# A change to a kernel

A Trainium2 kernel in raw Bass for eight cores. Each change is traced through the code before it is run; then its result is given, and at the end why.

## The inputs

From the reference program:

~~~python
kernel_name = 'mk_metaformer_d1_conv_nchw384_898b98'
~~~

The reference program's inputs, by name, type and shape, before any split over the cores:

~~~text
x: float32 [4, 384, 64, 64]
L0_conv_ln_w: float32 [96]
L0_conv_ln_b: float32 [96]
L0_conv_w_qkv: float32 [128, 96]
L0_conv_bn1_g: float32 [128]
L0_conv_bn1_b: float32 [128]
L0_conv_bn1_m: float32 [128]
L0_conv_bn1_v: float32 [128]
L0_conv_w_proj: float32 [384, 384]
L0_conv_bn2_g: float32 [384]
L0_conv_bn2_b: float32 [384]
L0_conv_bn2_m: float32 [384]
L0_conv_bn2_v: float32 [384]
L0_ffn_c_fc_1: float32 [1536, 32]
L0_ffn_c_fc_2: float32 [1, 12]
L0_ffn_c_proj_1: float32 [32, 1536]
L0_ffn_c_proj_2: float32 [12, 1]
~~~

## The kernel

This version passes the check below. Parts that the changes do not touch are left out, as marked.

~~~python
from contextlib import ExitStack
from itertools import chain
import numpy as np
import concourse.bass as bass
from concourse import mybir
F32, F16, BF16 = mybir.dt.float32, mybir.dt.float16, mybir.dt.bfloat16
ALU = mybir.AluOpType
ACT = mybir.ActivationFunctionType
AX = mybir.AxisListType
ds = bass.ds
B, C, H, W = 4, 384, 64, 64
N = H * W
# ... lines 13 to 15 left out
P = 128
PD, QK = 96, 16
QKV = 2 * QK + PD
KT = C // P
CH = 512
NCH = N // CH
NG = OWN // CH
TPC = CH // P
SKIP = C - PD
NT = N // P
DFF, DR, DB = 1536, 32, 12
JT = DFF // P
NSTK = 6 * QK
NROW = NSTK + 3
VP = 2 * PD + 2
# ... lines 31 to 34 left out
RING = 4
LN_IN_EPS, LN_ATTN_EPS, LN_FFN_EPS, BN_EPS = 1e-6, 1e-5, 1e-5, 1e-5
F16_TOP = 2.0 ** 14
SKIP_SCALE = 2.0 ** 9
# ... lines 39 to 41 left out
SCALE = QK ** -0.5
# ... lines 43 to 47 left out
NMX = TPC * NCH
LEAD = 3
SKIP_AT = (1, 3, 4, 7)
assert len(SKIP_AT) == NG
MAX_AT = [2, 0, 3, 3, 2, 2, 0, 3, 3, 3, 1, 0, 3, 3, 2, 2]
MAX_ROWS_AT = 11
FINISH_AT = (3, 5, 8, 13, 14)
LAST_FINISH_AT = (3, 5, 8, 10, 11)
# ... lines 56 to 62 stand in the diff
assert sum(PRODUCTS_AHEAD) + sum(PRODUCTS_AT) == (NG - 1) * TPC * TERMS
DOWN_AFTER, Z_COPY_AFTER, Z_TURN_AFTER, LAST_TURN_AT = 6, 15, 19, (8, 10, 11)
EARLY_TURNS = {0: (0, 0, 5), 1: (0, 1, 4), 2: (0, 2, 5), 3: (1, 0, 4), 4: (1, 1, 5), 5: (1, 2, 4)}
EARLY_PRODUCTS, PRODUCTS_FROM = 6, 6
EARLY_OUT = (8, 9, 11, 12)
NORMALISE_AT, SPLIT_AT = 13, 15
WP_SCALED_AT, WP_HIGH_AT, WP_LOW_AT = (0, 4), (0, 8), (2, 13)
# ... lines 70 to 72 left out
Z_BANK = 3
TILE_BANKS = (4, 5, 7)
TURN_BANK = 6
Z_AT = CH // 2
# ... lines 77 to 90 left out
def build(nc, A):
    ctx = ExitStack()
    with ctx:
        def sb(name, shape, dt=F32):
            return ctx.enter_context(nc.sbuf_tensor(name, shape, dt))
        def sem(name):
            return ctx.enter_context(nc.semaphore(name))
# ... lines 98 to 104 left out
        bias_qkv = sb("bias_qkv", [P, QKV])
        wp_hi = sb("wp_hi", [P, KT, C], F16)
        wp_lo = sb("wp_lo", [P, KT, C], F16)
        wp_raw = sb("wp_raw", [P, KT, C])
        fc_raw = sb("fc_raw", [P, DFF])
        fc1 = sb("fc1", [3 * DR, DFF], F16)
        p1t = sb("p1t", [P, JT, DR])
        p2_row = sb("p2_row", [P, C])
        sum_parts = sb("sum_parts", [P, DR])
        fold = sb("fold", [P, C])
        gelu_scale = sb("gelu_scale", [P, 1])
        binv_row = sb("binv_row", [P, C])
        shift_row = sb("shift_row", [P, C])
# ... lines 118 to 123 left out
        xm_hi = sb("xm_hi", [P, NG * TPC, C], F16)
        xm_lo = sb("xm_lo", [P, NG * TPC, C], F16)
        xtok = sb("xtok", [P, NCH, TPC, C])
        wide = sb("wide", [P, N])
        xch = wide[0:PD, :]
        cent = wide[:, 0:TPC * C].rearrange("p (t c) -> p t c", t=TPC)
        xc = [half_kb.bitcast(F16).rearrange("p (k a n) -> p k a n", k=KT, a=2)
              for half_kb in (wide[:, TPC * C:2 * TPC * C], fc_raw[:, :])]
        zs = wide[:, 3072:3584]
        pool32 = sb("pool32", [P, 8192])
        p32 = pool32[:, 0:RING * UW].rearrange("p (r n) -> p r n", r=RING)
        p_hi = pool32[:, 4096:6144].bitcast(F16).rearrange("p (r n) -> p r n", r=RING)
        p_lo = pool32[:, 6144:8192].bitcast(F16).rearrange("p (r n) -> p r n", r=RING)
        gel = pool32[:, 0:JT * CH].rearrange("p (j n) -> p j n", j=JT)
        spread = pool32[:, JT * CH:JT * CH + TPC * C].rearrange("p (t c) -> p t c", t=TPC)
        skip = sb("skip", [P, 2, TPC, SKIP])
        qkvf = sb("qkvf", [P, 2, TPC, QKV])
        qkf = sb("qkf", [P, 2, TPC, 2 * QK])
        rest = sb("rest", [P, 2, TPC, 2 * QK])
        parts = sb("parts", [P, 2, TPC, 3, 2 * QK], BF16)
        stk = sb("stk", [P, 2, TPC, 2 * P], BF16)
        bst = sb("bst", [P, 2, TPC, 2, 6])
        mv = sb("mv", [P, NCH, TPC, 2, 2])
        var = sb("var", [P, 2, 2, TPC])
# ... lines 148 to 153 stand in the diff
        nms = sb("nms", [P, TPC, 3], BF16)
        acs = sb("acs", [P, TPC, VP])
        attn = sb("attn", [P, TPC, PD])
        rsum = sb("rsum", [P, TPC])
        cst = sb("cst", [P, 2, TPC, 6])
        cmv = sb("cmv", [P, 2, TPC, 2])
        cvar = sb("cvar", [P, 2, TPC])
        crstd = sb("crstd", [P, 2, TPC])
        ur = sb("ur", [P, TPC, DR])
        uf = sb("uf", [P, 2, TPC, DR])
        us = sb("us", [P, 2, TPC, 3 * DR], F16)
        uc = sb("uc", [3 * DR, 2, CH], F16)
        ztok = sb("ztok", [P, 2, TPC, DR])
        raw_qkv = sb("raw_qkv", [P, PD])
        ln = sb("ln", [P, 2 * PD])
        bn1 = sb("bn1", [P, 4])
        bn2 = sb("bn2", [P, 2, KT])
        bvar = sb("bvar", [P, 4])
        binv = sb("binv", [P, 4])
        sc = sb("sc", [P, 16])
# ... lines 174 to 180 stand in the diff
        ps = ctx.enter_context(nc.psum_tensor("ps", [P, 8, 512], F32))
# ... lines 182 to 187 stand in the diff
        bn_var_ready = sem("bn_var_ready")
        w1_ready = sem("w1_ready")
        tau_ready = sem("tau_ready")
        tops_ready = sem("tops_ready")
        row_copied = sem("row_copied")
        wp_scaled = sem("wp_scaled")
        wp_high = sem("wp_high")
        fc_high = sem("fc_high")
        shift_step = sem("shift_step")
        mean_scaled = sem("mean_scaled")
# ... lines 198 to 201 left out
        qkv_loaded = sem("qkv_loaded")
        fc_ready = sem("fc_ready")
        x_arrived = [sem(f"x_arrived{j}") for j in range(NCH)]
# ... lines 205 to 208 left out
        a_skip = sem("a_skip")
        qkv_ready = sem("qkv_ready")
        qkv_scaled = sem("qkv_scaled")
        qk_biased = sem("qk_biased")
        qk_split = sem("qk_split")
        q_stacked = sem("q_stacked")
        k_stacked = sem("k_stacked")
        stk_turned = sem("stk_turned")
        stk_copied = sem("stk_copied")
        skip_f = sem("skip_f")
# ... lines 219 to 223 left out
        exp_done = sem("exp_done")
        high_act = sem("high_act")
        high_dve = sem("high_dve")
        low_dve = sem("low_dve")
# ... lines 228 to 259 left out
        stored = sem("stored")
        xtok_v = A["xtok"].rearrange("(t p) c -> p t c", p=P)
        out_v = A["out"].rearrange("(t p) c -> p t c", p=P)
        block = ctx.enter_context(nc.Block())
        @block.sync
        def _(sp):
# ... lines 266 to 277 stand in the diff
                if RESULTS_DVE[q]:
                    sp.wait_ge(out_dve, sum(len(r) for r in RESULTS_DVE[:q + 1]))
                sp.dma_start(out_v[:, q * TPC:(q + 1) * TPC, :], xtok[:, q, :, :]).then_inc(stored, 16)
            dve_before, pool_before = (sum(len(r) for r in of[:NG - 1]) for of in (RESULTS_DVE, RESULTS_POOL))
            for t in LAST_STORES:
                if t in RESULTS_POOL[-1]:
                    sp.wait_ge(out_pool, pool_before + RESULTS_POOL[-1].index(t) + 1)
                else:
                    sp.wait_ge(out_dve, dve_before + RESULTS_DVE[-1].index(t) + 1)
                sp.dma_start(out_v[:, (NG - 1) * TPC + t, :], xtok[:, NG - 1, t, :]).then_inc(stored, 16)
            sp.wait_ge(stored, 16 * (NG - 1 + TPC))
        @block.tensor
        def _(pe):
# ... lines 291 to 295 left out
            def set_up_scales():
# ... lines 297 to 299 left out
                mm(ps[0:PD, SET_UP_BANK, 0:1], ident[:, 2 * QK:], sc[:, 3:4], start=True, stop=True)
# ... lines 301 to 304 left out
            def qkv_products(j):
                pe.wait_ge(x_arrived[j], 32)
                if j >= 2:
                    pe.wait_ge(qkv_scaled, j - 1)
                for t in range(TPC):
                    last = mm(ps[:, j % 2, t * QKV:(t + 1) * QKV], xch[:, j * CH + t * P:j * CH + (t + 1) * P], w_qkv[:, :],
                              start=True, stop=True)
                last.then_inc(qkv_ready, 1)
            def turn_stacks(j):
                pe.wait_ge(k_stacked, j + 1)
                if j < NG:
                    pe.wait_ge(q_stacked, j + 1)
# ... lines 317 to 319 left out
                for t in range(TPC):
                    last = pe.transpose(bk[0:NROW, t * P:(t + 1) * P], stk[:, j % 2, t, 0:NROW], ident_b[:, :])
                    if j < NG:
                        last = pe.transpose(bk[0:NSTK, CH + t * P:CH + (t + 1) * P], stk[:, j % 2, t, P:P + NSTK],
                                            ident_b[:, :])
                last.then_inc(stk_turned, 1)
            def max_tile(gq, g, idx):
                t, c = divmod(idx, NCH)
# ... lines 328 to 337 left out
            def max_rows(gq):
                pe.wait_ge(mx_free, gq * MXC + NMX + 1)
                pe.wait_ge(nm_step, (gq + 1) * 6)
                for t in range(TPC):
                    last = pe.transpose(bank16(4, BF16)[0:3, t * P:(t + 1) * P], nms[:, t, :], ident_b[:, :])
                last.then_inc(mx_ready, 1)
            def scores(gq, g, i):
# ... lines 345 to 348 left out
                for h in range(KPU):
                    kt = KPU * i + h
                    last = mm(ps[:, 2 * (i % 2) + h, :], ks[0:NROW, kt * P:(kt + 1) * P], qs[0:NROW, ds(g * CH, CH)],
                              start=True, stop=True)
                last.then_inc(st_ready, 1)
            def values(gq, i, between=None):
                if i in POOL_LOW:
                    pe.wait_ge(low_pool, (gq + 1) * len(POOL_LOW) + (POOL_LOW.index(i) + 1))
                else:
                    pe.wait_ge(low_dve, (gq + 1) * len(DVE_LOW) + (DVE_LOW.index(i) + 1))
                if i == 0 and gq >= 1:
                    pe.wait_ge(acs_ready, gq * 2)
                for h in range(KPU):
# ... lines 362 to 364 left out
                    for t in range(TPC):
# ... lines 366 to 369 left out
                        last = mm(acc[:, 0:PD + 1], p_lo[:, i % RING, at:at + P], vs[:, kt, 0:PD + 1],
                                  start=False, stop=(kt == NT - 1), skip_group_check=True)
                last.then_inc(pv_done, 1)
# ... lines 373 to 399 left out
            def turn_input(q, k, bank):
# ... lines 401 to 409 left out
                for part, src in ((0, xm_hi), (1, xm_lo)):
                    for t in range(TPC):
                        last = pe.transpose(bk[:, part * CH + t * P:part * CH + (t + 1) * P],
                                            src[:, q * TPC + t, k * P:(k + 1) * P], ident_h[:, :])
                last.then_inc(xt_ready, 1)
            def project(q):
                terms = [(part, k, w) for k in range(KT) for part, w in ((0, wp_hi), (0, wp_lo), (1, wp_hi))]
                for t in range(TPC):
                    bk = ps[:, tile_bank(q, t), 0:C]
                    for n, (part, k, w) in enumerate(terms):
# ... lines 420 to 431 left out
                        last = mm(bk, xc[q % 2][:, k, part, t * P:(t + 1) * P], w[:, k, :], start=(n == 0), stop=(n == TERMS - 1))
                        if n == TERMS - 1:
                            last.then_inc(y_ready, 1)
                        yield
            def turn_u(q):
# ... lines 437 to 439 left out
                for t in range(TPC):
                    last = pe.transpose(bank16(u_bank(q), F16)[0:3 * DR, t * P:(t + 1) * P], us[:, q % 2, t, :], ident_h[:, :])
                last.then_inc(ut_ready, 1)
            def up(q, j):
                n = q * JT + j
# ... lines 445 to 452 left out
            def down(q, r):
                pe.wait_ge(g_ready, q * JT + 4 * r + 4 + len(UP_BANKS))
                if r == 0 and q >= 1:
                    pe.wait_ge(z_copied, q)
                for c in range(4):
                    last = mm(ps[c * DR:(c + 1) * DR, Z_BANK, :], p1t[:, 4 * r + c, :], gel[:, 4 * r + c, :],
                              start=(r == 0), stop=(r == JT // 4 - 1), tile_position=(0, c * DR))
                last.then_inc(down_done, 1)
            def turn_z(q):
# ... lines 462 to 464 left out
                for t in range(TPC):
                    last = mm(ps[:, TURN_BANK, Z_AT + t * DR:Z_AT + (t + 1) * DR], zs[:, t * P:(t + 1) * P], sum_parts[:, :],
                              start=True, stop=True)
                last.then_inc(zt_ready, 1)
            def phase_c():
                products = chain(*(project(q) for q in range(1, NG)))
                for n in range(NG * JT + Z_TURN_AFTER - JT + 1):
                    q, j = divmod(n, JT)
# ... lines 473 to 478 left out
                    if n in LAST_TURN_AT:
                        turn_input(NG - 1, LAST_TURN_AT.index(n), TURN_BANK)
# ... lines 481 to 484 left out
                    if step == 0 and 0 <= done < NG * JT // 4:
                        down(*divmod(done, JT // 4))
                    if n >= Z_TURN_AFTER and (n - Z_TURN_AFTER) % JT == 0:
                        turn_z((n - Z_TURN_AFTER) // JT)
            def phase_b():
                pe.wait_ge(v_lo, NCH)
# ... lines 491 to 494 left out
                        max_tile(1, 1, idx)
                for g in range(NG):
                    group(g, g, min(2, NG - 1 - g))
            set_up_qkv()
            pe.wait_ge(w_qkv_ready, 1)
            qkv_products(0)
# ... lines 501 to 509 stand in the diff
                first_max_chunk(j)
            phase_b()
            phase_c()
# ... lines 513 to 536 stand in the diff
                s = j % 2
                act.wait_ge(qkv_ready, j + 1)
                act.wait_ge(a_rstd, j + 1)
                if j >= 2:
                    act.wait_ge(v_lo, j - 1)
                    act.wait_ge(qk_biased, 2 * (j - 1))
                for t in range(TPC):
                    last = act.activation(qkvf[:, s, t, :], ps[:, j % 2, t * QKV:(t + 1) * QKV], ACT.Copy,
                                          scale=rstd[:, j, 1, t:t + 1])
                last.then_inc(qkv_scaled, 1)
                act.wait_ge(qkv_scaled, j + 1)
# ... lines 548 to 554 stand in the diff
                    last = act.activation(skip[:, s, t, :], xtok[:, j, t, PD:C], ACT.Relu,
                                          bias=skip_b[:, s, t:t + 1], scale=skip_s[:, s, t:t + 1])
                last.then_inc(skip_f, 1)
                act.wait_ge(skip_f, j + 1)
                act.activation(xm_hi[:, ds(j * TPC, TPC), PD:C], skip[:, s, :, :], ACT.Copy).then_inc(skip_hi, 1)
            def stack_k(j):
                s = j % 2
                act.wait_ge(qk_split, 3 * (j + 1))
                if j >= 2:
                    act.wait_ge(stk_turned, j - 1)
                for lo, n in ((0, 3), (3, 2), (5, 1)):
# ... lines 566 to 571 stand in the diff
                last = act.activation(ks[0:NROW, ds(j * CH, CH)], src[0:NROW, 0:CH], ACT.Copy)
                if j < NG:
                    last = act.activation(qs[0:NSTK, ds(j * CH, CH)], src[0:NSTK, CH:2 * CH], ACT.Copy)
                last.then_inc(stk_copied, 1)
            def exponentials(gq, i):
                n = gq * NU + i
                scores = ps[:, 2 * (i % 2):2 * (i % 2) + 2, :]
# ... lines 579 to 584 left out
                if j in POOL_LOW:
                    act.wait_ge(low_pool, (gq + (1 if i >= RING else 0)) * len(POOL_LOW) + (POOL_LOW.index(j) + 1))
                else:
                    act.wait_ge(low_dve, (gq + (1 if i >= RING else 0)) * len(DVE_LOW) + (DVE_LOW.index(j) + 1))
                act.activation(p32[:, i % RING, :].rearrange("p (h n) -> p h n", h=KPU), scores, ACT.Exp,
                               scale=SCALE).then_inc(exp_done, 1)
            def group(g):
                for i in range(NU):
                    exponentials(g, i)
                    if (g, i) == WP_HIGH_AT:
                        act.wait_ge(wp_scaled, 1)
                        act.activation(wp_hi[:, :, :], wp_raw[:, :, :], ACT.Copy, scale=top[:, 5:6]).then_inc(wp_high, 1)
                    if (g, i) == FC_HIGH_AT:
                        act.activation(fc1[:, :], fc_raw[0:3 * DR, :], ACT.Copy, scale=top[0:3 * DR, 7:8]).then_inc(fc_high, 1)
            def gelu(q, j):
                n = q * JT + j
                act.wait_ge(h_ready, n + 1)
                if q >= 1 and j % 4 == 0:
                    act.wait_ge(down_done, (q - 1) * (JT // 4) + j // 4 + 1)
                act.activation(gel[:, j, :], ps[:, UP_BANKS[n % len(UP_BANKS)], :], ACT.Gelu, scale=gelu_scale[:, 0:1]).then_inc(g_ready, 1)
            def copy_z(q):
                act.wait_ge(down_done, (q + 1) * (JT // 4))
                if q >= 1:
                    act.wait_ge(zt_ready, q)
                act.activation(zs[:, :], ps[:, Z_BANK, :], ACT.Copy).then_inc(z_copied, 1)
            def copy_turned(q, k, bank):
                act.wait_ge(xt_ready, q * KT + k + 1)
                act.activation(xc[q % 2][:, k, :, :].rearrange("p a n -> p (a n)"), bank16(bank, F16),
                               ACT.Copy).then_inc(xt_copied, 1)
            def phase_c():
                for k in range(KT):
                    copy_turned(2, k, UP_BANKS[k])
                for n in range(NG * JT + Z_COPY_AFTER - JT + 1):
                    q, j = divmod(n, JT)
                    if q < NG:
                        gelu(q, j)
                    if n in LAST_TURN_AT:
                        copy_turned(NG - 1, LAST_TURN_AT.index(n), TURN_BANK)
                    if n >= Z_COPY_AFTER and (n - Z_COPY_AFTER) % JT == 0:
                        copy_z((n - Z_COPY_AFTER) // JT)
            def copy_row():
                act.wait_ge(set_pe, 2)
                act.activation(binv_row[:, :], ps[:, ROW_BANK, 0:C], ACT.Copy).then_inc(row_copied, 1)
            act.wait_ge(set_dve, 1)
            act.activation(table[:, :], ones[:, 0:1], ACT.Exp)
# ... lines 630 to 635 stand in the diff
                if j == NCH - 3:
# ... lines 637 to 643 stand in the diff
                group(g)
            act.activation(table[:, :], ones[:, 0:1], ACT.Gelu)
            phase_c()
        @block.vector
        def _(v):
            v.sem_inc(mx_free, 2)
            v.sem_inc(low_dve, len(DVE_LOW))
# ... lines 651 to 661 left out
            link(v.memset(stk[:, :, :, NSTK:NROW], 1.0))
            link(v.memset(vs[:, :, PD:PD + 1], 1.0))
            def center_qkv():
                v.wait_ge(qkv_loaded, 16 * N_QKV_LOADS)
                link(v.tensor_scalar(bvar[:, 0:1], bn1[:, 3:4], BN_EPS, None, ALU.add))
                v.sem_inc(bn_var_ready, 1)
                v.tensor_tensor(w1, raw_qkv[:, :], ln[:, 0:PD], ALU.mult)
                link(v.tensor_tensor(junk, raw_qkv[:, :], ln[:, PD:], ALU.mult))
                v.tensor_reduce(sc[:, 1:2], w1, AX.X, ALU.add)
                link(v.tensor_reduce(sc[:, 0:1], junk, AX.X, ALU.add))
                v.tensor_scalar(sc[:, 1:2], sc[:, 1:2], 1.0 / PD, None, ALU.mult)
# ... lines 673 to 675 left out
            def set_up_qkv():
                v.wait_ge(set_pool, 1)
                link(v.tensor_tensor(binv[:, 0:1], binv[:, 0:1], bn1[:, 0:1], ALU.mult))
                v.scalar_tensor_tensor(sc[:, 10:11], sc[:, 0:1], binv[:, 0:1], bn1[:, 1:2], ALU.mult, ALU.add)
                link(v.tensor_scalar(sc[:, 11:12], sc[:, 2:3], binv[:, 0:1], float(PD), ALU.mult, ALU.mult))
                link(v.tensor_reduce(sc[:, 3:4], sc[:, 10:12], AX.X, ALU.add, apply_absolute_value=True))
                link(v.tensor_scalar(sc[:, 3:4], sc[:, 3:4], TINY, 1.0 / F16_TOP, ALU.max, ALU.mult))
                link(v.memset(sc[0:2 * QK, 3:4], 1.0))
                link(v.reciprocal(sc[:, 5:6], sc[:, 3:4]))
                v.tensor_tensor(sc[:, 6:7], sc[:, 10:11], sc[:, 5:6], ALU.mult)
                link(v.tensor_scalar(w1, w1, binv[:, 0:1], sc[:, 5:6], ALU.mult, ALU.mult))
                link(v.tensor_scalar(diag[:, :], ident[:, :], sc[:, 6:7], None, ALU.mult))
                v.sem_inc(w1_ready, 1)
                moments(0)
                v.wait_ge(set_pe, 1)
                link(v.tensor_copy(w_qkv[:, :], ps[0:PD, SET_UP_BANK, 0:P]))
                v.sem_inc(w_qkv_ready, 1)
                input_variance(0)
# ... lines 694 to 700 stand in the diff
                                apply_absolute_value=True)
                v.tensor_reduce(tops[:, 1:2], raw_f, AX.X, ALU.max, apply_absolute_value=True)
                link(v.tensor_copy(tops[:, 3:4], sc[:, 3:4]))
                link(v.memset(tops[0:2 * QK, 3:4], 1.0 / SKIP_SCALE))
                v.wait_ge(set_pool, 2)
                link(v.tensor_tensor(binv[:, 1:4], binv[:, 1:4], bn2[:, 0, :], ALU.mult))
                v.tensor_reduce(tops[:, 2:3], binv[:, 1:4], AX.X, ALU.max, apply_absolute_value=True)
                for k in range(KT):
                    last = v.tensor_scalar(diag_bn[:, k, :], ident[:, :], binv[:, 1 + k:2 + k], None, ALU.mult)
                link(last)
                v.sem_inc(tau_ready, 1)
            def set_up_tops():
                link(v.memset(col_scale[:, :], 1.0 / SKIP_SCALE))
                v.wait_ge(set_pe, 2)
                link(v.tensor_copy(col_scale[0:PD, 0:1], ps[0:PD, SET_UP_BANK, 0:1]))
                link(v.tensor_reduce(sc[0:4, 13:14], ps[0:4, SET_UP_BANK, 8:8 + P], AX.X, ALU.max))
                link(v.tensor_scalar(diag_top, ident[0:4, 0:4], sc[0:4, 13:14], None, ALU.mult))
# ... lines 718 to 723 stand in the diff
                link(v.tensor_scalar(top[:, 6:7], top[:, 1:2], TINY, 1.0 / F16_TOP, ALU.max, ALU.mult))
                v.reciprocal(top[:, 5:6], top[:, 4:5])
                link(v.reciprocal(top[:, 7:8], top[:, 6:7]))
                v.sem_inc(set_up, 1)
            def late_set_up(at):
                if at == WP_SCALED_AT:
                    for k in range(KT):
                        last = v.scalar_tensor_tensor(wp_raw[:, k, :], wp_raw[:, k, :], col_scale[:, k:k + 1], binv_row[:, :],
                                                      ALU.mult, ALU.mult)
                    last.then_inc(wp_scaled, 1)
                if at == WP_LOW_AT:
                    v.wait_ge(wp_high, 1)
                    v.scalar_tensor_tensor(wp_lo[:, :, :], wp_raw[:, :, :], top[:, 5:6], wp_hi[:, :, :],
                                           ALU.mult, ALU.subtract).then_inc(wp_ready, 1)
                if at == FC_LOW_AT:
                    v.wait_ge(fc_high, 1)
                    v.scalar_tensor_tensor(fc1[DR:2 * DR, :], fc_raw[DR:2 * DR, :], top[DR:2 * DR, 7:8], fc1[DR:2 * DR, :],
                                           ALU.mult, ALU.subtract).then_inc(wp_ready, 1)
                if at == FOLD_AT:
                    link(v.tensor_reduce(sc[:, 7:8], fold[:, :], AX.X, ALU.max, apply_absolute_value=True))
                    link(v.tensor_scalar(sc[:, 8:9], sc[:, 7:8], TINY, 1.0 / U_SCALE, ALU.max, ALU.mult))
                    link(v.reciprocal(sc[:, 9:10], sc[:, 8:9]))
                    link(v.tensor_scalar(fold[:, :], fold[:, :], sc[:, 9:10], None, ALU.mult))
                    v.tensor_tensor(gelu_scale[:, :], top[:, 6:7], sc[:, 8:9], ALU.mult).then_inc(wp_ready, 1)
                if at == SHIFT_AT:
                    v.wait_ge(shift_step, 1)
                    v.wait_ge(skip_f, 1)
                    v.tensor_tensor(xtok[:, 0, :, :], xtok[:, 0, :, :],
                                    shift_row[:, :].unsqueeze(1).to_broadcast([P, TPC, C]), ALU.add).then_inc(residual_ready, 1)
            def sums(j):
# ... lines 754 to 757 left out
                for t in range(TPC):
                    v.bn_stats(bst[:, s, t, 0, :], xtok[:, j, t, 0:PD])
                    last = v.bn_stats(bst[:, s, t, 1, :], xtok[:, j, t, PD:C])
                last.then_inc(a_stat, 1)
            def moments(j):
# ... lines 763 to 765 left out
                for t in range(TPC):
                    v.bn_aggr(mv[:, j, t, 0, :], bst[:, s, t, :, :].rearrange("p a n -> p (a n)"))
                    last = v.bn_aggr(mv[:, j, t, 1, :], bst[:, s, t, 0, :])
                last.then_inc(a_stat, 1)
            def input_variance(j):
                v.wait_ge(a_stat, j * 2 + 2)
                if j >= 2:
                    v.wait_ge(a_rstd, j - 1)
                v.tensor_scalar(var[:, j % 2, 0, :], mv[:, j, :, 0, 1], LN_IN_EPS, None, ALU.add).then_inc(a_eps, 1)
            def attention_variance(j):
# ... lines 776 to 811 stand in the diff
                v.tensor_reduce(mxp[:, t, c:c + 1], ps[:, 4 + idx % 2, :], AX.X, ALU.max).then_inc(mx_free, 1)
            def first_max(c, t):
                v.wait_ge(mx_ready, c * TPC + t + 1)
                v.tensor_reduce(mxp[:, t, c:c + 1], ps[:, first_max_bank(c, t), :], AX.X, ALU.max).then_inc(mx_free, 1)
            def max_parts(gq):
                v.wait_ge(mx_free, gq * MXC + NMX + 2)
                v.tensor_reduce(nmr[:, :], mxp[:, :, :], AX.X, ALU.max, negate=True).then_inc(nm_step, 1)
                v.wait_ge(nm_step, gq * 6 + 1)
                v.tensor_scalar(nm[:, :], nmr[:, :], EXP_SHIFT, None, ALU.add).then_inc(nm_step, 1)
# ... lines 821 to 831 left out
            def high_low(gq, i):
# ... lines 833 to 837 left out
                if i in DVE_LOW:
                    if i in DVE_HIGH:
                        v.wait_ge(high_dve, gq * len(DVE_HIGH) + (DVE_HIGH.index(i) + 1))
                    else:
                        v.wait_ge(high_act, gq * len(ACT_HIGH) + (ACT_HIGH.index(i) + 1))
# ... lines 843 to 845 left out
            def take_accumulators(gq):
                v.wait_ge(pv_done, (gq + 1) * NU + RING)
                for h in range(2):
                    v.tensor_copy(acs[:, 2 * h:2 * h + 2, 0:VN],
                                  ps[:, 6 + h, 0:2 * VP].rearrange("p (t n) -> p t n", t=2)[:, :, 0:VN]
                                  ).then_inc(acs_ready, 1)
            def finish_group(gq, g, step):
                at = ds(g * TPC, TPC)
                if step == 0:
                    v.wait_ge(acs_ready, (gq + 1) * 2)
                    v.reciprocal(rsum[:, :], acs[:, :, PD]).then_inc(post, 1)
                    v.tensor_tensor(attn[:, :, :], acs[:, :, 0:PD], acs[:, :, PD + 1:VN], ALU.add).then_inc(post, 1)
                if step == 1:
                    v.wait_ge(post, gq * 6 + 2)
                    v.tensor_tensor(attn[:, :, :], attn[:, :, :],
                                    rsum[:, :].unsqueeze(2).to_broadcast([P, TPC, PD]), ALU.mult).then_inc(post, 1)
                if step == 2:
                    v.wait_ge(post, gq * 6 + 3)
                    v.tensor_tensor(attn[:, :, :], attn[:, :, :],
                                    bias_qkv[:, 2 * QK:].unsqueeze(1).to_broadcast([P, TPC, PD]), ALU.add).then_inc(post, 1)
# ... lines 866 to 872 left out
            def group(gq, g, first, left):
                for i in range(NU):
# ... lines 875 to 890 left out
                    if i in finish_at and not first:
                        finish_group(gq - 1, g - 1, finish_at.index(i))
# ... lines 893 to 895 left out
                    if left == 0 and i in EARLY_OUT:
                        residual(0, EARLY_OUT.index(i))
# ... lines 898 to 905 left out
            def residual(q, t):
# ... lines 907 to 909 left out
                v.scalar_tensor_tensor(xtok[:, q, t, :], ps[:, tile_bank(q, t), 0:C], top[:, 4:5],
                                       xtok[:, q, t, :], ALU.mult, ALU.add).then_inc(x1_ready, 1)
# ... lines 912 to 921 left out
            def fold_tile(q, t):
                v.wait_ge(c_moments, q * TPC + t + 1)
                v.scalar_tensor_tensor(cent[:, t, :], xtok[:, q, t, :], cmv[:, q % 2, t, 0:1], fold[:, :],
                                       ALU.subtract, ALU.mult).then_inc(centred, 1)
                v.wait_ge(centred, q * TPC + t + 1)
                v.tensor_reduce(ur[:, t, :], cent[:, t, :].rearrange("p (a b) -> p a b", b=DB), AX.X,
                                ALU.add).then_inc(folded, 1)
            def normalise(q):
                tile_moments(q, TPC - 1)
                v.wait_ge(c_moments, (q + 1) * TPC)
                v.tensor_scalar(cvar[:, q % 2, :], cmv[:, q % 2, :, 1], LN_FFN_EPS, None, ALU.add).then_inc(c_var, 1)
                fold_tile(q, TPC - 1)
            def split_u(q):
# ... lines 935 to 937 left out
                v.tensor_tensor(uf[:, s, :, :], ur[:, :, :],
                                crstd[:, s, :].unsqueeze(2).to_broadcast([P, TPC, DR]), ALU.mult).then_inc(u_split, 1)
                v.wait_ge(u_split, q * 4 + 1)
                v.tensor_copy(us[:, s, :, 0:DR], uf[:, s, :, :]).then_inc(u_split, 1)
                v.tensor_copy(us[:, s, :, DR:2 * DR], uf[:, s, :, :]).then_inc(u_split, 1)
                v.wait_ge(u_split, q * 4 + 2)
                v.tensor_tensor(us[:, s, :, 2 * DR:3 * DR], uf[:, s, :, :], us[:, s, :, 0:DR],
                                ALU.subtract).then_inc(u_split, 1)
            def copy_u(q):
                v.wait_ge(ut_ready, q + 1)
                v.tensor_copy(uc[:, q % 2, :], bank16(u_bank(q), F16)[0:3 * DR, 0:CH]).then_inc(ut_copied, 1)
            def copy_zt(q):
# ... lines 950 to 952 left out
                v.tensor_copy(ztok[:, q % 2, :, :].rearrange("p t a -> p (t a)"),
                              ps[:, TURN_BANK, Z_AT:Z_AT + TPC * DR]).then_inc(zt_copied, 1)
            def results(q):
# ... lines 956 to 961 left out
                for n in range(len(tiles) + 1):
                    if n < len(tiles):
                        v.tensor_tensor(cent[:, tiles[n], :].rearrange("p (a b) -> p a b", b=DB),
                                        p2_row[:, :].rearrange("p (a b) -> p a b", b=DB),
                                        ztok[:, q % 2, tiles[n], :].unsqueeze(2).to_broadcast([P, DR, DB]),
                                        ALU.mult).then_inc(spread_dve, 1)
                    if 1 <= n:
                        t = tiles[n - 1]
                        v.wait_ge(spread_dve, before + n)
                        v.tensor_tensor(xtok[:, q, t, :], cent[:, t, :], xtok[:, q, t, :], ALU.add).then_inc(out_dve, 1)
# ... lines 972 to 997 left out
            center_qkv()
            sums(0)
            set_up_qkv()
            sums(1)
            set_up_identities()
            moments(1)
# ... lines 1004 to 1019 stand in the diff
                    if j >= 1:
                        first_max(j - 1, t)
                    if j + 2 < NCH and t == 0:
# ... lines 1023 to 1033 stand in the diff
            phase_b()
            phase_c()
        @block.gpsimd
        def _(g):
            g.sem_inc(low_pool, len(POOL_LOW))
            def root(out, of, powers):
                return g.tensor_tensor(out, of, powers, ALU.pow)
            def rstd_a(j):
# ... lines 1042 to 1047 stand in the diff
                g.tensor_tensor(rest[:, s, :, :], qkf[:, s, :, :], parts[:, s, :, 0, :], ALU.subtract).then_inc(qk_split, 1)
                g.wait_ge(qk_split, 3 * j + 1)
                g.tensor_copy(parts[:, s, :, 1, :], rest[:, s, :, :]).then_inc(qk_split, 1)
                g.wait_ge(qk_split, 3 * j + 2)
                g.tensor_tensor(parts[:, s, :, 2, :], rest[:, s, :, :], parts[:, s, :, 1, :], ALU.subtract).then_inc(qk_split, 1)
            def low_v(j):
                tiles = ds(j * TPC, TPC)
                g.wait_ge(v_hi, j + 1)
                g.tensor_tensor(vs[:, tiles, PD + 1:VN], qkvf[:, j % 2, :, 2 * QK:], vs[:, tiles, 0:PD],
                                ALU.subtract).then_inc(v_lo, 1)
            def low_skip(j):
                tiles = ds(j * TPC, TPC)
                g.wait_ge(skip_hi, j + 1)
                g.tensor_tensor(xm_lo[:, tiles, PD:C], skip[:, j % 2, :, :], xm_hi[:, tiles, PD:C],
                                ALU.subtract).then_inc(skip_lo, 1)
            def shift_residual(q):
                g.wait_ge(shift_step, 1)
                g.wait_ge(skip_f, q + 1)
                g.tensor_tensor(xtok[:, q, :, :], xtok[:, q, :, :],
                                shift_row[:, :].unsqueeze(1).to_broadcast([P, TPC, C]), ALU.add).then_inc(residual_ready, 1)
            def results(q):
# ... lines 1069 to 1072 left out
                for t in RESULTS_POOL[q]:
                    g.tensor_tensor(spread[:, t, :].rearrange("p (a b) -> p a b", b=DB), p2_row[:, :].rearrange("p (a b) -> p a b", b=DB),
                                    ztok[:, q % 2, t, :].unsqueeze(2).to_broadcast([P, DR, DB]), ALU.mult).then_inc(spread_pool, 1)
                for n, t in enumerate(RESULTS_POOL[q]):
                    g.wait_ge(spread_pool, before + n + 1)
                    g.tensor_tensor(xtok[:, q, t, :], spread[:, t, :], xtok[:, q, t, :], ALU.add).then_inc(out_pool, 1)
# ... lines 1079 to 1081 left out
            def low_parts(gq):
                for i in POOL_LOW:
                    if i in DVE_HIGH:
                        g.wait_ge(high_dve, gq * len(DVE_HIGH) + (DVE_HIGH.index(i) + 1))
                    else:
                        g.wait_ge(high_act, gq * len(ACT_HIGH) + (ACT_HIGH.index(i) + 1))
                    g.wait_ge(exp_done, gq * NU + i + 3)
                    g.tensor_tensor(p_lo[:, i % RING, :], p32[:, i % RING, :], p_hi[:, i % RING, :],
                                    ALU.subtract).then_inc(low_pool, 1)
            g.wait_ge(bn_var_ready, 1)
            root(binv[:, 0:1], bvar[:, 0:1], expo[:, 0:1]).then_inc(set_pool, 1)
            rstd_a(0)
# ... lines 1094 to 1102 stand in the diff
                    low_v(NCH - 1)
                if j + 2 < NCH:
# ... lines 1105 to 1115 stand in the diff
            for q in range(NG):
                if SKIP_AT[q] == NCH - 1:
                    low_skip(q)
            for gq in range(NG):
                low_parts(gq)
            rstd_c(0, 0)
            for q in range(1, NG):
# ... lines 1123 to 1129 left out
_WEIGHTS = {"L0_conv_ln_w": "ln_w", "L0_conv_ln_b": "ln_b", "L0_conv_w_qkv": "w_qkv",
            "L0_conv_bn1_g": "bn1_g", "L0_conv_bn1_b": "bn1_b", "L0_conv_bn1_m": "bn1_m", "L0_conv_bn1_v": "bn1_v",
            "L0_conv_w_proj": "w_proj", "L0_conv_bn2_g": "bn2_g", "L0_conv_bn2_b": "bn2_b", "L0_conv_bn2_m": "bn2_m",
            "L0_conv_bn2_v": "bn2_v", "L0_ffn_c_fc_1": "c_fc_1", "L0_ffn_c_fc_2": "c_fc_2",
            "L0_ffn_c_proj_1": "c_proj_1", "L0_ffn_c_proj_2": "c_proj_2"}
def shape_constants():
    return {"ident": np.eye(P, dtype=np.float32), "sum_parts": np.tile(np.eye(DR, dtype=np.float32), (P // DR, 1))}
def kernel(**inputs):
# ... lines 1138 to 1140 left out
    shared["w_proj_t"] = np.ascontiguousarray(shared.pop("w_proj").T)
    shared["fc1_t"] = np.ascontiguousarray(shared["c_fc_1"].T)
    shared["proj1_t"] = np.ascontiguousarray(shared.pop("c_proj_1").T)
    shared["c2_row"] = np.concatenate([shared.pop("c_fc_2").reshape(DB)] * DR)
    shared["p2_row"] = np.concatenate([shared.pop("c_proj_2").reshape(DB)] * DR)
# ... lines 1146 to 1148 left out
    x = np.asarray(inputs["x"]).reshape(B, C, N)
    in_maps = []
    for core in range(CORES):
# ... lines 1152 to 1158 left out
    aps["out"] = nc.dram_tensor("out_0", (OWN, C), F32, kind="ExternalOutput").ap()
    build(nc, aps)
    r = run_bass_kernel_spmd(nc, in_maps, core_ids=list(range(CORES)))
    out = np.empty((B, C, N), np.float32)
    for core in range(CORES):
        image, half = divmod(core, SHARES)
        out[image, :, half * OWN:(half + 1) * OWN] = r.results[core]["out_0"].T
    return out.reshape(B, C, H, W)
~~~

## The check

Each version is built for the chip and then run in the instruction-level simulator with its race detector on. The run must end, and the outputs must be finite and agree with the reference within bounds. A version can fail by a data race, a semaphore race, a deadlock, NaN or inf, wrong values, a read of memory that it has not written, or a refusal by the build. The simulator fills memory that was never written with NaN and refuses most reads of bytes that still belong to an earlier tile. The race detector takes semaphore waits and drains, with what follows from them, as order. Queue order serves between TensorE's matmuls and transposes, except in the row-tile case below; on another engine it does not order a compute instruction's write after an earlier compute instruction's read, whatever the distance. It also counts as data races, when nothing orders them, two engines on one PSUM bank and 32-partition quadrant, reads included; two matmuls from different row tiles of one tiling mode into one bank and quadrant; and two Pool instructions in which different Q7 cores both read or both write the same 16 partitions, the cores being counted from each operand's start partition. A wait on an engine's compute instruction covers its earlier compute instructions. Most reads of SBUF or PSUM bytes last written under another tensor's name are refused, padding included.

## Change 1, to the kernel above

~~~diff
--- before.py
+++ after.py
@@ -56,7 +56,8 @@
 assert len(FINISH_AT) == TPC + 1
 MAX_EARLY = sum(MAX_AT[MAX_ROWS_AT:])
 assert sum(MAX_AT) == NMX
-N_QKV_LOADS, N_LOADS = 4, 14
+N_QKV_LOADS, N_SCALE_LOADS, N_LOADS = 4, 4, 14
+SCALES_AT, TOPS_AT, BOUNDS_AT = 5, 6, 7
 TERMS = 3 * KT
 PRODUCTS_AHEAD = (6, 6, 6, 0)
 PRODUCTS_AT = [5] * 6 + [2] * 2 + [5, 5, 4, 3] + [2] * 6 + [3] * 6 + [3] * 3
@@ -148,6 +149,7 @@
         rstd = sb("rstd", [P, NCH, 2, TPC])
         skip_s = sb("skip_s", [P, 2, TPC])
         skip_b = sb("skip_b", [P, 2, TPC])
+        skip_m = sb("skip_m", [P, 2, TPC])
         mxp = sb("mxp", [P, TPC, NCH])
         nm = sb("nm", [P, TPC])
         nmr = sb("nmr", [P, TPC])
@@ -174,7 +176,7 @@
         diag = sb("diag", [P, P])
         raw_f = pool32[:, 0:384]
         diag_bn = pool32[:, 384:768].rearrange("p (k n) -> p k n", k=KT)
-        bn_mean = pool32[:, 768:1152]
+        bn_mean = acs[:, :, :].rearrange("p t n -> p (t n)")[:, 0:C]
         w1 = pool32[:, 1920:2016]
         junk = pool32[:, 2016:2112]
         diag_top = pool32[0:4, 2112:2116]
@@ -182,6 +184,7 @@
         def bank16(b, dt):
             return ps[:, b, :].bitcast(dt)
         w_loaded = sem("w_loaded")
+        scales_loaded = sem("scales_loaded")
         set_dve = sem("set_dve")
         set_pe = sem("set_pe")
         set_pool = sem("set_pool")
@@ -266,12 +269,28 @@
             sp.dma_start(raw_qkv[:, :], A["w_qkv"]).then_inc(qkv_loaded, 16)
             sp.dma_start(ln[:, :], A["ln"].partition_broadcast(P)).then_inc(qkv_loaded, 16)
             for j in range(NCH):
-                if j == 1:
-                    sp.wait_ge(qkv_loaded, 16 * N_QKV_LOADS)
-                if j == 3:
-                    sp.wait_ge(w_loaded, 16 * N_LOADS)
                 sp.dma_start(xch[:, ds(j * CH, CH)], A["x"][:, ds(j * CH, CH)]).then_inc(x_arrived[j], 16)
                 sp.dma_start(xtok[:, j, :, :], xtok_v[:, j * TPC:(j + 1) * TPC, :]).then_inc(x_arrived[j], 16)
+            scale_loads = [
+                (bn2[:, 0, :], A["bn2_g"].rearrange("(k p) -> p k", p=P)),
+                (bn2[:, 1, :], A["bn2_v"].rearrange("(k p) -> p k", p=P)),
+                (raw_f, A["c_fc_1"].rearrange("(p j) a -> p (j a)", p=P)),
+                (wp_raw[:, :, :], A["w_proj_t"].rearrange("(k p) o -> p k o", p=P)),
+            ]
+            loads = [
+                (bn_mean, A["bn2_m"].partition_broadcast(P)), (shift_row[:, :], A["bn2_b"].partition_broadcast(P)),
+                (sum_parts[:, :], A["sum_parts"]), (p2_row[:, :], A["p2_row"].partition_broadcast(P)),
+                (fold[:, :], A["c2_row"].partition_broadcast(P)),
+                (fc_raw[0:DR, :], A["fc1_t"]), (fc_raw[DR:2 * DR, :], A["fc1_t"]), (fc_raw[2 * DR:3 * DR, :], A["fc1_t"]),
+                (p1t[:, 0:JT // 2, :], A["proj1_t"][0:DFF // 2].rearrange("(j p) a -> p j a", p=P)),
+                (p1t[:, JT // 2:, :], A["proj1_t"][DFF // 2:].rearrange("(j p) a -> p j a", p=P)),
+            ]
+            assert (len(scale_loads), len(scale_loads) + len(loads)) == (N_SCALE_LOADS, N_LOADS)
+            with nc.allow_non_contiguous_dma(reason="small vectors, once"):
+                for dst, src in scale_loads:
+                    sp.dma_start(dst, src).then_inc(scales_loaded, 16)
+                for dst, src in loads:
+                    sp.dma_start(dst, src).then_inc(w_loaded, 16)
             for q in range(NG - 1):
                 if RESULTS_POOL[q]:
                     sp.wait_ge(out_pool, sum(len(r) for r in RESULTS_POOL[:q + 1]))
@@ -501,9 +520,9 @@
             qkv_products(1)
             for j in range(NCH):
                 turn_stacks(j)
-                if j == 1:
+                if j == SCALES_AT + 1:
                     set_up_scales()
-                if j == 3:
+                if j == TOPS_AT + 1:
                     set_up_tops()
                 if j + 2 < NCH:
                     qkv_products(j + 2)
@@ -513,24 +532,10 @@
         @block.scalar
         def _(act):
             qkv_loads = [(bn1[:, :], A["bn1"]), (ident[:, :], A["ident"])]
-            loads = [
-                (bn2[:, 0, :], A["bn2_g"].rearrange("(k p) -> p k", p=P)),
-                (bn2[:, 1, :], A["bn2_v"].rearrange("(k p) -> p k", p=P)),
-                (wp_raw[:, :, :], A["w_proj_t"].rearrange("(k p) o -> p k o", p=P)),
-                (raw_f, A["c_fc_1"].rearrange("(p j) a -> p (j a)", p=P)),
-                (bn_mean, A["bn2_m"].partition_broadcast(P)), (shift_row[:, :], A["bn2_b"].partition_broadcast(P)),
-                (sum_parts[:, :], A["sum_parts"]), (p2_row[:, :], A["p2_row"].partition_broadcast(P)),
-                (fold[:, :], A["c2_row"].partition_broadcast(P)),
-                (fc_raw[0:DR, :], A["fc1_t"]), (fc_raw[DR:2 * DR, :], A["fc1_t"]), (fc_raw[2 * DR:3 * DR, :], A["fc1_t"]),
-                (p1t[:, 0:JT // 2, :], A["proj1_t"][0:DFF // 2].rearrange("(j p) a -> p j a", p=P)),
-                (p1t[:, JT // 2:, :], A["proj1_t"][DFF // 2:].rearrange("(j p) a -> p j a", p=P)),
-            ]
-            assert (len(qkv_loads) + 2, len(loads)) == (N_QKV_LOADS, N_LOADS)
+            assert len(qkv_loads) + 2 == N_QKV_LOADS
             with nc.allow_non_contiguous_dma(reason="small vectors, once"):
                 for dst, src in qkv_loads:
                     act.dma_start(dst, src).then_inc(qkv_loaded, 16)
-                for dst, src in loads:
-                    act.dma_start(dst, src).then_inc(w_loaded, 16)
             act.sem_inc(exp_done, 2)
             act.sem_inc(g_ready, len(UP_BANKS))
             def scale_qkv(j):
@@ -548,7 +553,7 @@
                 act.activation(vs[:, ds(j * TPC, TPC), 0:PD], qkvf[:, s, :, 2 * QK:], ACT.Copy).then_inc(v_hi, 1)
             def skip_values(j):
                 s = j % 2
-                act.wait_ge(a_skip, 2 * (j + 1))
+                act.wait_ge(a_skip, 3 * (j + 1))
                 if j >= 2:
                     act.wait_ge(skip_lo, j - 1)
                 for t in range(TPC):
@@ -566,6 +571,12 @@
                     last = act.activation(stk[:, s, :, lo * QK:(lo + n) * QK].rearrange("p t (l c) -> p t l c", l=n),
                                           parts[:, s, :, 0:n, QK:2 * QK], ACT.Copy)
                 last.then_inc(k_stacked, 1)
+            def stack_q(j):
+                s = j % 2
+                for part, (lo, n) in enumerate(((0, 3), (3, 2), (5, 1))):
+                    last = act.activation(stk[:, s, :, P + lo * QK:P + (lo + n) * QK].rearrange("p t (l c) -> p t l c", l=n),
+                                          parts[:, s, :, part:part + 1, 0:QK].to_broadcast([P, TPC, n, QK]), ACT.Copy)
+                last.then_inc(q_stacked, 1)
             def copy_stacks(j):
                 act.wait_ge(stk_turned, j + 1)
                 src = bank16(2, BF16)
@@ -630,6 +641,8 @@
             scale_qkv(0)
             for j in range(NCH):
                 stack_k(j)
+                if j < NG:
+                    stack_q(j)
                 if j + 1 < NCH - 1:
                     scale_qkv(j + 1)
                 copy_stacks(j)
@@ -637,7 +650,7 @@
                     scale_qkv(NCH - 1)
                 if j in SKIP_AT:
                     skip_values(SKIP_AT.index(j))
-                if j == 2:
+                if j == SCALES_AT + 1:
                     copy_row()
             act.wait_ge(set_up, 1)
             for g in range(NG):
@@ -694,7 +707,7 @@
                 attention_variance(0)
                 link(v.tensor_copy(bias_qkv[:, :], ps[:, ROW_BANK, 0:P]))
             def set_up_scales():
-                v.wait_ge(w_loaded, 16 * N_LOADS)
+                v.wait_ge(scales_loaded, 16 * N_SCALE_LOADS)
                 link(v.tensor_scalar(bvar[:, 1:4], bn2[:, 1, :], BN_EPS, None, ALU.add))
                 v.sem_inc(bn_var_ready, 1)
                 v.tensor_reduce(tops[:, 0:1], wp_raw[:, :, :].rearrange("p k n -> p (k n)"), AX.X, ALU.max,
@@ -718,6 +731,7 @@
                 v.sem_inc(tops_ready, 1)
             def set_up_bounds():
                 v.wait_ge(set_pe, 3)
+                v.wait_ge(w_loaded, 16 * (N_LOADS - N_SCALE_LOADS))
                 link(v.tensor_copy(top[:, 0:4], ps[:, SET_UP_BANK, 256:260]))
                 link(v.tensor_scalar(top[:, 4:5], top[:, 0:1], top[:, 2:3], top[:, 3:4], ALU.mult, ALU.mult))
                 v.tensor_scalar(top[:, 4:5], top[:, 4:5], TINY, 1.0 / W_TOP, ALU.max, ALU.mult)
@@ -776,36 +790,6 @@
                 v.wait_ge(a_eps, j + 1)
                 v.scalar_tensor_tensor(var[:, j % 2, 1, :], var[:, j % 2, 0, :], LN_ATTN_EPS, mv[:, j, :, 1, 1],
                                        ALU.mult, ALU.add).then_inc(a_var, 1)
-            def bias_qk(j):
-                s = j % 2
-                v.wait_ge(qkv_scaled, j + 1)
-                if j >= 2:
-                    v.wait_ge(qk_split, 3 * (j - 1))
-                    v.wait_ge(k_stacked, j - 1)
-                    if j - 2 < NG:
-                        v.wait_ge(q_stacked, j - 1)
-                v.tensor_tensor(qkf[:, s, :, :], qkvf[:, s, :, 0:2 * QK],
-                                bias_qkv[:, 0:2 * QK].unsqueeze(1).to_broadcast([P, TPC, 2 * QK]),
-                                ALU.add).then_inc(qk_biased, 1)
-                v.wait_ge(qk_biased, 2 * j + 1)
-                v.tensor_copy(parts[:, s, :, 0, :], qkf[:, s, :, :]).then_inc(qk_biased, 1)
-            def skip_scales(j):
-                s = j % 2
-                if j >= 2:
-                    v.wait_ge(skip_f, j - 1)
-                v.tensor_scalar(skip_s[:, s, :], rstd[:, j, 0, :], SKIP_SCALE, None, ALU.mult).then_inc(a_skip, 1)
-                v.wait_ge(a_skip, j * 2 + 1)
-                v.scalar_tensor_tensor(skip_b[:, s, :], mv[:, j, :, 0, 0], -1.0, skip_s[:, s, :],
-                                       ALU.mult, ALU.mult).then_inc(a_skip, 1)
-            def stack_q(j):
-                s = j % 2
-                v.wait_ge(qk_split, 3 * (j + 1))
-                if j >= 2:
-                    v.wait_ge(stk_turned, j - 1)
-                for part, (lo, n) in enumerate(((0, 3), (3, 2), (5, 1))):
-                    last = v.tensor_copy(stk[:, s, :, P + lo * QK:P + (lo + n) * QK].rearrange("p t (l c) -> p t l c", l=n),
-                                         parts[:, s, :, part:part + 1, 0:QK].to_broadcast([P, TPC, n, QK]))
-                last.then_inc(q_stacked, 1)
             def max_tile(gq, idx):
                 t, c = divmod(idx, NCH)
                 v.wait_ge(mx_ready, gq * (NMX + 1) + idx + 1)
@@ -1004,16 +988,8 @@
             input_variance(1)
             attention_variance(1)
             for j in range(NCH):
-                if j < NCH - 1:
-                    bias_qk(j)
-                if j == NCH - 2:
-                    bias_qk(NCH - 1)
                 if j + 2 < NCH:
                     sums(j + 2)
-                if j in SKIP_AT:
-                    skip_scales(SKIP_AT.index(j))
-                if j < NG:
-                    stack_q(j)
                 if j + 2 < NCH:
                     moments(j + 2)
                 for t in range(TPC):
@@ -1023,11 +999,11 @@
                         input_variance(j + 2)
                     if j + 2 < NCH and t == 1:
                         attention_variance(j + 2)
-                if j == 0:
+                if j == SCALES_AT:
                     set_up_scales()
-                if j == 2:
+                if j == TOPS_AT:
                     set_up_tops()
-                if j == 3:
+                if j == BOUNDS_AT:
                     set_up_bounds()
             for t in range(TPC):
                 first_max(NCH - 1, t)
@@ -1042,6 +1018,26 @@
                 g.wait_ge(a_var, j + 1)
                 root(rstd[:, j, :, :].rearrange("p a t -> p (a t)"), var[:, j % 2, :, :].rearrange("p a t -> p (a t)"),
                      expo[:, :]).then_inc(a_rstd, 1)
+            def bias_qk(j):
+                s = j % 2
+                g.wait_ge(qkv_scaled, j + 1)
+                if j >= 2:
+                    g.wait_ge(k_stacked, j - 1)
+                    if j - 2 < NG:
+                        g.wait_ge(q_stacked, j - 1)
+                g.tensor_tensor(qkf[:, s, :, :], qkvf[:, s, :, 0:2 * QK],
+                                bias_qkv[:, 0:2 * QK].unsqueeze(1).to_broadcast([P, TPC, 2 * QK]),
+                                ALU.add).then_inc(qk_biased, 1)
+                g.wait_ge(qk_biased, 2 * j + 1)
+                g.tensor_copy(parts[:, s, :, 0, :], qkf[:, s, :, :]).then_inc(qk_biased, 1)
+            def skip_scales(j):
+                s = j % 2
+                if j >= 2:
+                    g.wait_ge(skip_f, j - 1)
+                g.tensor_scalar(skip_s[:, s, :], rstd[:, j, 0, :], SKIP_SCALE, None, ALU.mult).then_inc(a_skip, 1)
+                g.tensor_scalar(skip_m[:, s, :], mv[:, j, :, 0, 0], -1.0, None, ALU.mult).then_inc(a_skip, 1)
+                g.wait_ge(a_skip, j * 3 + 2)
+                g.tensor_tensor(skip_b[:, s, :], skip_m[:, s, :], skip_s[:, s, :], ALU.mult).then_inc(a_skip, 1)
             def split_qk(j):
                 s = j % 2
                 g.wait_ge(qk_biased, 2 * (j + 1))
@@ -1094,9 +1090,13 @@
             rstd_a(1)
             for j in range(NCH):
                 if j < NCH - 1:
+                    bias_qk(j)
                     split_qk(j)
                 if j == NCH - 2:
+                    bias_qk(NCH - 1)
                     split_qk(NCH - 1)
+                if j in SKIP_AT:
+                    skip_scales(SKIP_AT.index(j))
                 if j < NCH - 1:
                     low_v(j)
                 if j == NCH - 2:
@@ -1105,11 +1105,12 @@
                     rstd_a(j + 2)
                 if j - 1 in SKIP_AT:
                     low_skip(SKIP_AT.index(j - 1))
-                if j == 0:
+                if j == SCALES_AT:
                     g.wait_ge(bn_var_ready, 2)
                     root(binv[:, 1:4], bvar[:, 1:4], expo[:, 0:3]).then_inc(set_pool, 1)
-                if j == 3:
+                if j == NCH - 1:
                     g.wait_ge(row_copied, 1)
+                    g.wait_ge(w_loaded, 16 * (N_LOADS - N_SCALE_LOADS))
                     g.tensor_tensor(bn_mean, bn_mean, binv_row[:, :], ALU.mult).then_inc(mean_scaled, 1)
                     g.wait_ge(mean_scaled, 1)
                     g.tensor_tensor(shift_row[:, :], shift_row[:, :], bn_mean, ALU.subtract).then_inc(shift_step, 1)
~~~

### Trace

1. The diff, in order.
- Constants: `N_SCALE_LOADS` 4, `N_LOADS` 14, set-up positions 5, 6, 7.
- New `skip_m`, 32 bytes per partition; `bn_mean` moves from `pool32[:, 768:1152]` to a view of `acs`; new semaphore `scales_loaded`.
- SP: two waits between x loads go; 4 loads on `scales_loaded` and 10 on `w_loaded` follow the x loads. ACT loses those loads.
- PE: `set_up_scales` at j=6, `set_up_tops` at j=7.
- ACT: `skip_values` waits for `3 * (j + 1)`; `stack_q` arrives; `copy_row` at j=6.
- DVE: loses `bias_qk`, `skip_scales`, `stack_q`; set-up functions at j=5, 6, 7; `set_up_bounds` waits for `w_loaded`.
- Pool: gains `bias_qk` and `skip_scales`; root at j=5; mean and shift at j=7.

2. Load counts. `scale_loads` has 4 entries, so `scales_loaded` ends at 64, and DVE waits for 16 * 4 = 64. `loads` has 10, ending at 160; both waiters ask 16 * (14 - 4) = 160. The assertion compares (4, 14) and holds. Only full counts are awaited, so the Trainium skill's warning about partial counts on a shared DMA semaphore does not bite. Other `w_loaded` waits, if any, would be in omitted lines.

3. Does each loaded buffer have a covering wait? `bn2`, `raw_f` and `wp_raw` are read in DVE `set_up_scales` after the 64. `fc_raw` is read by ACT `FC_HIGH_AT` after `act.wait_ge(set_up, 1)`, and DVE increments `set_up` after its 160 wait. `fold` is read by DVE later. `shift_row`, `bn_mean` and `p2_row` are read by Pool after its own 160 wait. `p1t` and `sum_parts` are read by PE in phase C, behind ACT's exponentials. All are covered.

4. Is the removal of SP's waits between x loads a hazard? Each x chunk has its own semaphore and its own destination, and `qkv_products` waits for 32 on it. It is only pacing.

5. `bn_mean` in `acs`. 4 * 194 = 776 columns hold 384. DMA is the first writer, under the same tensor. Could DVE `take_accumulators(0)` overwrite it while Pool reads? It waits for `pv_done`, which follows `values`, which waits for `low_pool` on the POOL_LOW units; Pool issues `low_parts(0)` after the shift subtraction. A wait on an engine's compute instruction covers its earlier compute instructions, so the write is ordered. Pool's own product-to-subtraction step has `g.wait_ge(mean_scaled, 1)`.

6. Does Pool `bias_qk(0)` read `bias_qkv` before DVE has written it? Formerly one engine did both. Now DVE ends `set_up_qkv` with `link(v.tensor_copy(bias_qkv...))` and only afterwards issues `attention_variance(1)`, which raises `a_var` to 2. Pool runs `rstd_a(1)`, with `g.wait_ge(a_var, j + 1)` = 2, before its loop. That orders the read.

7. Reuse in `bias_qk`. For j=2 the `qk_split` wait is gone, so `qkf[:, 0]` is rewritten after the read by `split_qk(0)` on the same queue, which queue order does not order. The remaining `k_stacked >= 1` comes from ACT `stack_k(0)`, which waited for `qk_split >= 3`; the order follows. `parts` slot 0 is also read by ACT `stack_q(0)`; `q_stacked >= 1` covers it. For j=6, j-2 = 4 is not below NG, and no `stack_q(4)` exists. For j=7, `k_stacked >= 6`. Inside, `qk_biased >= 2j+1` orders the copy, and `split_qk` waits for 2(j+1), 14 then 16 at the tail. `rest` is covered the same way.

8. `skip_scales` on Pool. For index 0 at j=1: does it read `rstd[:, 0]`, written by Pool itself, without a wait? `bias_qk(1)` waited for `qkv_scaled >= 2`, and ACT's scaling waited for `a_rstd >= 2`, so the write is ordered. `mv` comes from DVE and is covered by the `a_var` waits. Increments: two, wait for 2, third makes 3; index 1 waits for 5 and reaches 6; index 3 waits for 11 and reaches 12. ACT waits for 3, 6, 9, 12. Slot reuse at index 2 waits for `skip_f >= 1`, after ACT's wait for `a_skip >= 3`, so `skip_m` and `skip_s` reuse is ordered too. Operands are fp32 SBUF with start partition 0, so each Q7 core keeps its own partitions. The operations are a scalar multiply and a two-input multiply, and (-mean) * scale keeps the value.

9. ACT `stack_q`. It follows `stack_k(j)`, whose waits are `qk_split >= 3(j+1)` and `stk_turned >= j-1`; both also serve the q columns 128 to 223, disjoint from k's 0 to 95. The input is a broadcast [P, 4, n, 16] in SBUF and the output is bf16. PE also reads the ones columns 96 to 98, set by DVE memset; with `q_stacked` no longer from DVE, the order runs memset, `a_var`, Pool, `qk_split`, ACT `k_stacked`, PE. It closes.

10. Deadlock, early and middle. Pool j=0 needs `qkv_scaled` 1, given by ACT before its loop. `rstd_a(2)` needs `a_var` 3 from DVE j=0, which needs nothing later. At j=3, Pool `rstd_a(5)` needs DVE `attention_variance(5)`, after `first_max(2, ...)`, after PE chunk 2, after ACT `copy_stacks(2)`; ACT's `scale_qkv(3)` there asks `qk_biased` 4 and `v_lo` 2, from Pool j=1. `skip_values(1)` at j=3 needs Pool's j=3 `skip_scales`, placed before `rstd_a`. No cycle.

11. Deadlock at the end. DVE j=5 raises `bn_var_ready` to 2; Pool j=5 takes the root and raises `set_pool`; DVE continues to `tau_ready`. Pool's j=5 `rstd_a(7)` needs DVE's variance earlier in j=5. PE j=6 turns stacks, which needs Pool's `split_qk(6)`, then sets up scales; DVE j=6 waits for `set_pe` 2; ACT j=6 copies the row; PE j=7 uses `tops_ready`; DVE j=7 waits for `set_pe` 3; Pool j=7 waits for `row_copied`. Each producer precedes its consumer. ACT `scale_qkv(7)` at j=5 needs `qk_biased` 12 and `v_lo` 6, both from Pool j=5 ahead of its root wait.

12. Late reads against phase B. `p32` overlays `raw_f`, `diag_bn` and `diag_top`; ACT's exponentials follow `set_up`, after every reader. `binv_row` is read by DVE at (0, 4), while ACT issues `copy_row` before all exponentials; the DVE waits on them stand in omitted lines. PE's group work needs the max rows, which need DVE's `max_parts`, after `set_up_bounds`; so set-up bank reads are over before scores or values write. The set-up bank numbers and `first_max_bank` are omitted, so their disjointness from chunks 5 to 7 cannot be checked.

13. Weighing: no printed line gives a failure. The riskiest new access is Pool's read of `bias_qkv`, closed by `g.wait_ge(a_var, j + 1)` in `rstd_a(1)`; next is the overlay of `bn_mean` on `acs`, closed by `low_pool`. The omitted bank map leaves some doubt about a PSUM conflict. The forecast is a pass.

Verdict before the run: it passes the check (chance of passing: 77 in 100).

### Result

The version passed the check. It also gave the right result on a Trainium2 chip.

## Why change 1 passed

A near version failed with a data race:

~~~text
RaceCondition: Single-core race (core 0)
WRITE(pool32) without proper synchronization with prior op READ(pool32) which is Pool instruction #80, but this WRITE is only synchronized with Pool instructions through #78.
Prior Instruction I-4105 :  PL TensorTensor wait:S[mean_scaled]>=1 out=[dt.float32@shift_row_set:[[384, 128], [1, 384]]] in=[dt.float32@shift_row_set:[[384, 128], [1, 384]], dt.float32@pool32_set+768:[[8192, 128], [1, 384]]] op=AluOpType.subtract  update:S[shift_step]++1
[cut]
~~~

From that version to this one:

~~~diff
--- before.py
+++ after.py
@@ -177,5 +177,5 @@
         raw_f = pool32[:, 0:384]
         diag_bn = pool32[:, 384:768].rearrange("p (k n) -> p k n", k=KT)
-        bn_mean = pool32[:, 768:1152]
+        bn_mean = acs[:, :, :].rearrange("p t n -> p (t n)")[:, 0:C]
         w1 = pool32[:, 1920:2016]
         junk = pool32[:, 2016:2112]
@@ -732,4 +732,5 @@
             def set_up_bounds():
                 v.wait_ge(set_pe, 3)
+                v.wait_ge(w_loaded, 16 * (N_LOADS - N_SCALE_LOADS))
                 link(v.tensor_copy(top[:, 0:4], ps[:, SET_UP_BANK, 256:260]))
                 link(v.tensor_scalar(top[:, 4:5], top[:, 0:1], top[:, 2:3], top[:, 3:4], ALU.mult, ALU.mult))
~~~

The place most easily broken is the late mean and shift work. Pool now does it at `if j == NCH - 1:`, and its last instruction reads `bn_mean` in `tensor_tensor(shift_row[:, :], shift_row[:, :], bn_mean, ALU.subtract)`.

The near version kept `bn_mean` in `pool32[:, 768:1152]`. The message names that read: I-4105, `pool32_set+768`, 384 columns, Pool instruction #80. It says the write is synchronized with Pool only through #78. The writer is cut off; likely it is an ACT exponential into `p32`, columns 0 to 4095 of `pool32`. ACT waits for `set_up`, which DVE raises without waiting for Pool's subtraction, and the first `RING` exponentials wait on `low_pool` or `low_dve` counts that `sem_inc` gives at the start. The `w_loaded` wait that the diff also adds to `set_up_bounds` orders the DMA loads before `set_up`, not Pool's subtraction, so the move of `bn_mean` is what removes this race.

The passing kernel before the change did this work at Pool j=3, ahead of later `split_qk` work that ACT's `stack_k` awaits.

Here `bn_mean` is a view of `acs`. Its next writer, `take_accumulators(0)`, waits for `pv_done`; `values` waits for `low_pool` on the `POOL_LOW` units, and Pool issues `low_parts(0)` after the subtraction. By the check's stated rule, a wait on an engine's compute instruction covers its earlier compute instructions. The code and that rule decide.

The trace in hindsight. The forecast was right. Step 5 decided it: it took the new home of `bn_mean` through `pv_done` and `low_pool` back past Pool's subtraction, and the near version's race is what that chain avoids. Step 13 ranked `bias_qkv` first and this overlay second; the run behind the message shows the overlay's old place to be a live fault.

Recounted: 4 * 194 = 776 columns, loads 64 and 160, `a_skip` 3 to 12, `qk_biased` 14 and 16, `qk_split` 3.

Steps 2, 11 and 12 leaned on left-out lines: other `w_loaded` waits, PE's set-up waits, the bank map and the DVE waits ahead of `binv_row`. The pass settles these doubts for the simulator, and the right result on the chip agrees.

To carry over. When set-up work moves later on one engine, check each scratch buffer it reads against the next writer of the same bytes, and find a wait in that writer's chain that covers the last read.
